# A change to a kernel

A Trainium2 kernel in raw Bass for eight cores. Each change is traced through the code before it is run; then its result is given, and at the end why.

## The inputs

The reference program's inputs, by name, type and shape, before any split over the cores:

~~~text
L0_attn_x: float32 [8, 512, 128]
L0_attn_Wq: float32 [128, 1024]
L0_attn_Wk: float32 [128, 1024]
L0_attn_Wv: float32 [128, 1024]
L0_attn_Wo: float32 [1024, 128]
L0_attn_rel_emb: float32 [32, 16]
L0_ffn_gate_w: float32 [2, 128]
L0_ffn_w1: float32 [2, 128, 512]
L0_ffn_b1: float32 [2, 512]
L0_ffn_w2: float32 [2, 512, 128]
L0_ffn_b2: float32 [2, 128]
L0_ffn_sw1: float32 [128, 512]
L0_ffn_sb1: float32 [512]
L0_ffn_sw2: float32 [512, 128]
L0_ffn_sb2: float32 [128]
L0_c: float32 [8, 128]
L0_wmod: float32 [128, 768]
~~~

## The kernel

This version passes the check below. Parts that the changes do not touch are left out, as marked.

~~~python
from contextlib import ExitStack
import numpy as np
import concourse.bass as bass
from concourse import mybir
F32 = mybir.dt.float32
F16 = mybir.dt.float16
BF16 = mybir.dt.bfloat16
ALU = mybir.AluOpType
ACT = mybir.ActivationFunctionType
AXX = mybir.AxisListType.X
CORES = 8
P = 128
S, D = 512, 128
H, DK = 16, 64
TPB = S // P
PAIRS = H // 2
RING = 3
HID, EXPERTS = 512, 3
HC = HID // P
CHUNKS = EXPERTS * HC
EPS = 1e-5
BUCKETS, EXACT = 32, 8
FAR = 91
BAND = 2 * FAR + P - 2
OFFS = 2 * (FAR + P - 2) + 1
M_ROW = DK
M_SCALE = 32.0
K_HI, Q_HI, K_LO, Q_LO = range(4)
FAR_ROW = M_ROW + 1
FAR_ROWS = 4 * TPB
B_ROWS = FAR_ROW + FAR_ROWS
HALF = H // 2
T_ID, T_HI, T_LO, T_HEAD = 0, P, P + 1, P + 2
T_C = T_HEAD + HALF
T_B1 = T_C + 1
T_B2 = T_B1 + 12
T_GATE = T_B2 + 3
T_REL = T_GATE + 2
T_COLS = T_REL + BUCKETS
PAIR_COLS = 4 * P
WQ, WK, WV, WO = 0, P, 2 * P, 3 * P
W1 = PAIRS * PAIR_COLS
# ... lines 43 to 48 stand in the diff
ACT_PARTS = ((0, 0), (0, 1))
# ... lines 50 to 55 stand in the diff
    return [kt for kt in range(TPB) if kt not in pool_lo_tiles(n, hh)]
def lo_count(tiles, n, hh):
    return sum(len(tiles(i, j)) for i in range(n + 1) for j in range(2) if (i, j) <= (n, hh))
def band_of(kt):
    first = P * kt - FAR + 1
    q0, q1 = max(0, first), min(S, first + BAND)
    return q0, q1, q0 - first
HALF_ORDER = ((0, 1, 2, 3), (1, 2, 3, 0))
HALF_TILES = [(half, hh, kt) for half in range(2) for hh in range(2) for kt in HALF_ORDER[half]]
def half_band(half, kt):
    q0, q1, c0 = band_of(kt)
    a, b = max(q0, half * S // 2), min(q1, (half + 1) * S // 2)
    return (a, b, c0 + a - q0) if a < b else None
def half_bands(j):
    return sum(half_band(half, kt) is not None for half, _, kt in HALF_TILES[:j + 1])
def bucket_of(n):
    a = abs(n)
    b = a if a < EXACT else EXACT + sum(a * a >= 64 * 2 ** j for j in range(1, EXACT))
    return b + (BUCKETS // 2 if n < 0 else 0)
def shape_constants():
    onehot = np.zeros((BUCKETS, OFFS), np.float32)
    for m in range(OFFS):
        onehot[bucket_of(OFFS // 2 - m), m] = 1
    select = np.zeros((BUCKETS, P), np.float32)
    masks = np.zeros((P, 2 + HALF), np.float32)
    indicator = np.zeros((P, S), np.float16)
    keyrows = np.zeros((1 + FAR_ROWS, S), np.float16)
# ... lines 83 to 97 left out
def adaln_program(nc, ins, consts, out):
    x_d = ins["x"].rearrange("(t p) d -> p t d", p=P)
# ... lines 100 to 103 left out
    with ctx:
        ctx.enter_context(nc.allow_non_contiguous_dma(reason="small transposed vectors"))
        def sb(name, shape, dt=F32):
            return ctx.enter_context(nc.sbuf_tensor(name, shape, dt))
        def sem(name):
            return ctx.enter_context(nc.semaphore(name))
        twin = [ctx.enter_context(nc.psum_tensor(f"twin{i}", [P, 2 * S], F32)) for i in range(4)]
        bank = [twin[i // 2][:, i % 2 * S:i % 2 * S + S] for i in range(8)]
# ... lines 112 to 116 left out
        w_raw = sb("w_raw", [P, WCOLS])
        wqk_hi = sb("wqk_hi", [P, PAIRS * 2 * P], F16)
        w2_hi = sb("w2_hi", [P, WCOLS - W2], F16)
        w_lo = sb("w_lo", [P, WCOLS], F16)
# ... lines 121 to 156 left out
        mod = sb("mod", [P, 6])
        gate_diag = sb("gate_diag", [P, 3 * P])
        out_rows = sb("out_rows", [P, 2 * P])
        wo_gated = sb("wo_gated", [P, 2 * P])
        gates = sb("gates", [P, 6])
        b2_sum = sb("b2_sum", [P, 2])
        b2g = sb("b2g", [P, 1])
        gate_step = sb("gate_step", [P, 1])
        ones = sb("ones", [P, P])
        idle = sb("idle", [P, S], BF16)
        gate32 = sb("gate32", [P, P])
        gate_hi = sb("gate_hi", [P, P], F16)
        gate_lo = sb("gate_lo", [P, P], F16)
        stats = sb("stats", [P, TPB * 6])
        mean_var = sb("mean_var", [P, TPB * 2])
        var_eps = sb("var_eps", [P, TPB])
        minus_half = sb("minus_half", [P, TPB])
        rstd = sb("rstd", [P, TPB])
        hid, hid_lo, xm = probs[:, 0:4 * S], probs_lo[:, 0:4 * S], probs_lo[:, 4 * S:8 * S]
        last_probs, last_lo = op_b[:, 0:16 * S].bitcast(F32), op_b[:, 16 * S:24 * S]
        (tables_in, buckets_in, x_in, wmod_in, wmod_rest_in, indicator_in, keyrows_in, max_keys_in, bias_out, far_out,
         far_in, stored) = map(sem, ("tables_in", "buckets_in", "x_in", "wmod_in", "wmod_rest_in", "indicator_in",
                                     "keyrows_in", "max_keys_in", "bias_out", "far_out", "far_in", "stored"))
        spread_a = [sem("spread_a0"), sem("spread_a1")]
        spread_b = [sem("spread_b0"), sem("spread_b1")]
        first_spread = sem("first_spread")
# ... lines 183 to 189 stand in the diff
            sem, ("exp_loaded", "silu", "mod_mm", "mod_out", "mod_ready"))
        rel_step, rel_turned, rel_mm, far_mm, bias_row = map(sem, ("rel_step", "rel_turned", "rel_mm", "far_mm", "bias_row"))
        far_step = sem("far_step")
        gates_ready, ffn_ready, gate_diff, gate_cast = sem("gates_ready"), sem("ffn_ready"), sem("gate_diff"), sem("gate_cast")
        wqk_hi_done, w_lo_pool = sem("wqk_hi_done"), sem("w_lo_pool")
        minus_filled, rest_done, qkv_lo_act = sem("minus_filled"), sem("rest_done"), sem("qkv_lo_act")
        proj_copied, qkv_lo_pool = sem("proj_copied"), sem("qkv_lo_pool")
        exp_band = sem("exp_band")
        ffn_hi_done, ffn_lo_done, hid_lo_pool = sem("ffn_hi_done"), sem("ffn_lo_done"), sem("hid_lo_pool")
        rows_copied, last_ctx_out, x_biased = sem("rows_copied"), sem("last_ctx_out"), sem("x_biased")
        ones_in_v, halves, idle_filled = sem("ones_in_v"), sem("halves"), sem("idle_filled")
        ln = [{k: sem(f"ln{ph}_{k}") for k in ("stats", "aggr", "eps", "rstd", "xn", "xT", "h32", "hi", "lo")}
              for ph in range(2)]
        (proj_done, scores_done, tops_done, top_done, topT_done, mrow_done, qkv_hi, qkv_lo, exp_done, band_done,
         lo_dve, lo_pool, pv_done, recip_done, norm_done, ctxT_done, ctx_out, wo_done) = map(
            sem, ("proj_done", "scores_done", "tops_done", "top_done", "topT_done", "mrow_done", "qkv_hi",
                  "qkv_lo", "exp_done", "band_done", "lo_dve", "lo_pool", "pv_done", "recip_done",
                  "norm_done", "ctxT_done", "ctx_out", "wo_done"))
        y_scaled = sem("y_scaled")
        diag_done, spread_gate, wo_ready = sem("diag_done"), sem("spread_gate"), sem("wo_ready")
        attn_out, resid, x_kept = sem("attn_out"), sem("resid"), sem("x_kept")
        gate_done, masked, up_done, hid_done, hid_lo_done, down_done, y_done = map(
            sem, ("gate_done", "masked", "up_done", "hid_done", "hid_lo_done", "down_done", "y_done"))
        block = ctx.enter_context(nc.Block())
        def st_bank(kt):
            return bank[kt % 2]
        PV, PROJ, TURN, WOUT = bank[4], bank[5], bank[6], bank[7]
        FIRST_BANKS = (bank[2], bank[3], TURN, bank[1])
# ... lines 218 to 222 left out
        def pv_bank(n, hh):
            return PROJ if n >= PAIRS - 2 and hh == 0 else PV
        LAST_PV = (PROJ, PV)
        RESID_BANKS = (bank[3], bank[2])
        GATE_BANK, MOE_BANKS = WOUT, (PV, TURN)
        UP_BANKS = (bank[0], bank[1], PROJ)
        LN_BANKS = ((bank[0], bank[1]), (PROJ, TURN))
        ROW_BANKS = (PROJ, TURN, TURN, TURN)
        LEFT, RIGHT = HALVES = slice(0, S // 2), slice(S // 2, S)
        LAST = PAIRS - 1
        def last_tile(hh, kt, a, b):
            return slice((hh * TPB + kt) * S + a, (hh * TPB + kt) * S + b)
# ... lines 235 to 242 left out
        PROJ_BANK = {(0, 1): PV, (1, 1): PV, (2, 1): PV}
        MOD_BANK, REL_BANK = bank[2], bank[3]
        def proj_bank(n, k):
            return PROJ_BANK.get((n, k), PROJ)
        def part(n, i):
            o = ((n % RING) * 4 + i) * S
            return slice(o, o + S)
# ... lines 250 to 272 left out
        def w_cols(n, part):
            o = n * PAIR_COLS + part
            return slice(o, o + P)
        def w_top(o, count=P):
            return w_raw[:, o:o + count].bitcast(BF16)[:, 1:2 * count:2]
# ... lines 278 to 284 left out
        def biases_in(queue, n):
            toeplitz = bass.AP(tensor=bias_scratch.tensor, offset=bias_scratch.offset + 2 * n * OFFS,
                               ap=[[1, P], [OFFS, 2], [1, BAND]])
            cols = slice(1 + 2 * n * BAND, 1 + 2 * (n + 1) * BAND)
            queue.dma_start(exp_bias[:, cols].rearrange("p (h c) -> p h c", h=2), toeplitz).then_inc(bias_in[n], 16)
        def row_tile(ph, t):
            return (x if ph == 0 else RESID_BANKS[2 * t // TPB])[:, t * P:t * P + P]
        @block.sync
        def _(sp):
            def load_pair(n, first=0, end=PAIR_COLS):
                cols = slice(n * PAIR_COLS + first, n * PAIR_COLS + end)
                sp.dma_start(w_raw[:, cols], ins["w"][:, cols]).then_inc(*pair_loaded(n, end - P))
            def key_rows(first, end, signal):
                sp.dma_start(op_b[M_ROW + first:M_ROW + end, :].rearrange("p (s c) -> p s c", c=2 * S)[:, :, S:2 * S],
                             consts["keyrows"][first:end, :].unsqueeze(1).to_broadcast([end - first, H, S])
                             ).then_inc(signal, 16)
            sp.dma_start(x[:, :].rearrange("p (t d) -> p t d", d=D), x_d).then_inc(x_in, 16)
            load_pair(0, 0, WV)
            sp.dma_start(buckets[:, :], consts["buckets"]).then_inc(buckets_in, 16)
            sp.dma_start(indicator[:, :], consts["indicator"]).then_inc(indicator_in, 16)
# ... lines 305 to 310 left out
            sp.dma_start(wmod[:, 2 * D:], ins["wmod"][:, 2 * D:]).then_inc(wmod_rest_in, 16)
            def max_row_in(rows, n, h):
                o = cols_b(n, h)
                return sp.dma_start(op_b[M_ROW:M_ROW + 1, o:o + S].rearrange("o (t c) -> o t c", c=P),
                                    rows[h * TPB:h * TPB + TPB, :])
            def max_rows_in(n):
                sp.wait_ge(mrow_done, n + 1)
                for h in range(n == 0, 2):
                    max_row_in(max_row, n, h).then_inc(mrow_in, 16)
            def spread_a_hi(n, h, signal):
                o, first = cols_a(n, h), part(n, K_HI).start
                sp.dma_start(op_a[0:DK, o:o + 2 * S], parts[h * DK:h * DK + DK, first:first + 2 * S]).then_inc(signal, 16)
            def spread_a_lo(n, h, signal):
                o, first = cols_a(n, h), part(n, K_HI).start
                source = parts[h * DK:h * DK + DK, first:first + 4 * S].rearrange("p (i c) -> p i c", c=S)
                sp.dma_start(op_a[DK:P, o:o + 2 * S].rearrange("p (i c) -> p i c", c=S),
                             source[:, K_HI:Q_LO + 1:Q_LO - K_HI, :]).then_inc(signal, 16)
            def spread_b_parts(n, h, signal):
                o, first = cols_b(n, h), part(n, Q_HI).start
                sp.dma_start(op_b[0:DK, o:o + 2 * S], parts[h * DK:h * DK + DK, first:first + 2 * S]).then_inc(signal, 16)
            def spread(n):
                sp.wait_ge(qkv_hi, nth(n, 1))
                for h in range(2):
                    spread_a_hi(n, h, spread_a[n % 2])
                sp.wait_ge(*lo_part_done(n, 0))
                for h in range(2):
                    spread_a_lo(n, h, spread_a[n % 2])
                sp.wait_ge(*lo_part_done(n, 1))
                for h in range(2):
                    spread_b_parts(n, h, spread_b[n % 2])
            sp.wait_ge(qkv_hi, nth(0, 1))
            spread_a_hi(0, 0, first_spread)
            sp.wait_ge(far_step, 8)
            sp.dma_start(far_scratch.rearrange("(g p) c -> p g c", g=2),
                         far_stage[:, :].rearrange("p (g c) -> p g c", g=2)).then_inc(far_out, 16)
            sp.wait_ge(bias_row, 1)
            sp.dma_start(bias_scratch, eb_row[:, :]).then_inc(bias_out, 16)
            spread_a_hi(0, 1, spread_a[0])
            sp.wait_ge(*lo_part_done(0, 0))
            spread_a_lo(0, 0, first_spread)
            sp.wait_ge(far_out, 16)
            sp.dma_start(op_b[FAR_ROW:B_ROWS, :].rearrange("p (s c) -> p s c", c=2 * S)[:, :, 0:S],
                         far_scratch.rearrange("(s p) c -> p s c", p=FAR_ROWS)).then_inc(far_in, 16)
            sp.wait_ge(*lo_part_done(0, 1))
            spread_b_parts(0, 0, first_spread)
            sp.wait_ge(first_mrow_done, 1)
            max_row_in(first_max_row, 0, 0).then_inc(first_mrow_in, 16)
            sp.wait_ge(bias_out, 16)
            biases_in(sp, 0)
            spread_a_lo(0, 1, spread_a[0])
            spread_b_parts(0, 1, spread_b[0])
            max_rows_in(0)
            spread(1)
            load_pair(4)
            for it in range(PAIRS):
                if it < LAST:
                    biases_in(sp, it + 1)
                if it + 5 < PAIRS:
                    load_pair(it + 5)
                if it < LAST:
# ... lines 371 to 380 stand in the diff
                sp.dma_start(out_d[:, tiles, :], x[:, HALVES[half]].rearrange("p (t d) -> p t d", d=D)).then_inc(stored, 16)
            sp.wait_ge(stored, 32)
        @block.gpsimd
        def _(pool):
            def inverse_std(ph, half):
                tiles = slice(2 * half, 2 * half + 2)
                pool.wait_ge(halves, 1)
                pool.wait_ge(ln[ph]["eps"], half + 1)
                pool.tensor_tensor(rstd[:, tiles], var_eps[:, tiles], minus_half[:, tiles],
                                   ALU.pow).then_inc(ln[ph]["rstd"], 1)
            def pair_weights_lo(n, first=0, end=PAIR_COLS):
                if first == 0:
                    pool.wait_ge(wqk_hi_done, n + 1)
                    o = n * PAIR_COLS
                    mm = pool.tensor_tensor(w_lo[:, o:o + WV], w_raw[:, o:o + WV], qk_hi(n, 0, 2), ALU.subtract)
                if end > WV:
                    pool.wait_ge(*pair_loaded(n, WV))
                    o = n * PAIR_COLS + WV
                    mm = pool.tensor_tensor(w_lo[:, o:o + P], w_raw[:, o:o + P], w_top(o), ALU.subtract)
                mm.then_inc(w_lo_pool, 1)
            def far_constants():
                both, lo, rows = far[:, 0:2], far[:, 2:4], far[:, 4:6]
                pool.wait_ge(far_step, 2)
                pool.tensor_copy(far_hi[:, :], both).then_inc(far_step, 1)
                pool.wait_ge(far_step, 3)
                pool.tensor_tensor(lo, both, far_hi[:, :], ALU.subtract).then_inc(far_step, 1)
                pool.tensor_scalar(rows, far_hi[:, :], part_hi, None, ALU.mult)
# ... lines 408 to 418 left out
                                       v_hi[:, o:o + 2 * TPB * VP].rearrange("p (a c) -> p a c", c=VP)[:, :, 0:DK],
                                       ALU.subtract).then_inc(qkv_lo_pool, 1)
                else:
                    pool.tensor_tensor(parts[:, part(n, LO_PART[k])], copy[:, :], parts[:, part(n, HI_PART[k])],
                                       ALU.subtract).then_inc(qkv_lo_pool, 1)
            pool.memset(v_hi[:, :].rearrange("p (a c) -> p a c", c=VP)[:, :, DK:VP], 1.0).then_inc(ones_in_v, 1)
            pool.memset(ones[:, :], 1.0)
            inverse_std(0, 0)
            inverse_std(0, 1)
            pair_weights_lo(0, 0, WV)
            pool.wait_ge(tables_in, 16)
            far_constants()
            pair_weights_lo(0, WV)
            pair_weights_lo(1)
            pair_weights_lo(2)
            lo_part(1, 1)
            def lower_parts(n, hh):
                for kt in pool_lo_tiles(n, hh):
                    o = (hh * TPB + kt) * S
                    pool.wait_ge(exp_done, 8 * n + 4 * hh + kt + 1)
                    pool.wait_ge(band_done, 8 * n + 4 * hh + kt + 1)
                    pool.tensor_tensor(probs_lo[:, o:o + S], probs[:, o:o + S],
                                       probs[:, o:o + S].bitcast(BF16)[:, 1:2 * S:2],
                                       ALU.subtract).then_inc(lo_pool, 1)
            def ffn_weights_lo(k):
                block = FFN_ORDER[k]
# ... lines 445 to 451 stand in the diff
                    top = w2_hi[:, o - W2:o - W2 + PAIR_COLS]
                pool.tensor_tensor(w_lo[:, cols], w_raw[:, cols], top, ALU.subtract).then_inc(ffn_lo_done, 1)
            def gate_difference():
                pool.tensor_tensor(gate_step[:, :], gateT[:, 1:2], gateT[:, 0:1], ALU.subtract).then_inc(gate_diff, 1)
                pool.tensor_tensor(b2_sum[:, 0:1], b2T[:, 0:1], b2T[:, 1:2], ALU.add)
                pool.drain()
                pool.tensor_tensor(b2_sum[:, 1:2], b2_sum[:, 0:1], b2T[:, 2:3], ALU.add)
            def expert_constants():
                pool.wait_ge(gate_cast, 2)
                pool.tensor_tensor(gate_lo[:, :], gate32[:, :], gate_hi[:, :], ALU.subtract)
                pool.wait_ge(gates_ready, 1)
                pool.tensor_scalar(b2g[:, :], gates[:, 1:2], b2_sum[:, 1:2], None, ALU.mult).then_inc(ffn_ready, 1)
            for it in range(LAST):
                if it == 4:
                    gate_difference()
                if it == LAST - 1:
                    expert_constants()
                lower_parts(it, 0)
                if it + 3 < PAIRS:
                    pair_weights_lo(it + 3)
                if it == LAST - 2:
                    ffn_weights_lo(0)
                if it == LAST - 1:
                    ffn_weights_lo(1)
                    ffn_weights_lo(2)
                lower_parts(it, 1)
            ffn_weights_lo(3)
            def last_lower_part(half, hh, i):
                kt = HALF_ORDER[half][i]
                j = HALF_TILES.index((half, hh, kt))
                cols = last_tile(hh, kt, half * S // 2, (half + 1) * S // 2)
                pool.wait_ge(exp_done, 8 * LAST + j + 1)
                pool.wait_ge(band_done, 8 * LAST + half_bands(j))
                pool.tensor_tensor(last_lo[:, cols], last_probs[:, cols],
                                   last_probs[:, cols].bitcast(BF16)[:, 1:S:2], ALU.subtract).then_inc(lo_pool, 1)
            def hidden_lo(j):
                o = (j % 4) * S
                if j >= 4:
                    pool.wait_ge(down_done, j - 3)
                pool.wait_ge(hid_done, j + 1)
                pool.tensor_tensor(hid_lo[:, o:o + S // 2], hid[:, o:o + S // 2],
                                   hid[:, o:o + S // 2].bitcast(BF16)[:, 1:S:2], ALU.subtract).then_inc(hid_lo_pool, 1)
            def residual_with_bias(half):
                pool.wait_ge(x_kept, half + 1)
                pool.wait_ge(rows_copied, 1)
                rows = x[:, HALVES[half]].rearrange("p (t d) -> p t d", d=D)
                pool.tensor_tensor(rows, rows, out_rows[:, P:2 * P].unsqueeze(1).to_broadcast([P, TPB // 2, D]),
                                   ALU.add).then_inc(x_biased, 1)
# ... lines 500 to 513 stand in the diff
            hidden_lo(11)
            residual_with_bias(1)
            hidden_lo(15)
            hidden_lo(19)
            hidden_lo(23)
        @block.scalar
        def _(act):
            act.dma_start(tables[:, :], ins["tables"]).then_inc(tables_in, 16)
            act.dma_start(wmod[:, 0:2 * D], ins["wmod"][:, 0:2 * D]).then_inc(wmod_in, 16)
            act.wait_ge(halves, 1)
            act.activation(cT[:, 2:3], minus_half[:, 0:1], ACT.Exp).then_inc(exp_loaded, 1)
            act.wait_ge(tables_in, 16)
            act.activation(cT[:, 1:2], tables[:, T_C:T_C + 1], ACT.Exp, scale=-1.0).then_inc(silu, 1)
            act.activation(minus_ident[:, :], ident, ACT.Copy, scale=-1.0).then_inc(minus_filled, 1)
            def qk_weights_hi(n):
                act.wait_ge(*pair_loaded(n, WQ))
                o = n * PAIR_COLS
# ... lines 531 to 537 stand in the diff
                s, psum = ln[ph], LN_BANKS[ph][half]
                act.wait_ge(s["xT"], half + 1)
                if ph == 0 and half == 1:
                    act.wait_ge(s["h32"], 1)
                if ph == 1:
                    act.wait_ge(s["xT"], 4)
                act.activation(hT_hi[:, HALVES[half]], psum[:, HALVES[half]], ACT.Identity,
                               bias=mod[:, shift:shift + 1], scale=mod[:, scale:scale + 1]).then_inc(s["hi"], 1)
            def modulate_tile_hi(t, shift, scale):
                s, rows = ln[1], slice(t * P, t * P + P)
                act.wait_ge(s["xT"], t + 1)
                if t == 1:
                    act.wait_ge(s["h32"], 1)
                act.activation(hT_hi[:, rows], ROW_BANKS[t][:, rows], ACT.Identity,
                               bias=mod[:, shift:shift + 1], scale=mod[:, scale:scale + 1]).then_inc(s["hi"], 1)
            qk_weights_hi(0)
            act.wait_ge(mod_ready, 1)
            modulate_hi(0, 0, 0, 1)
            modulate_hi(0, 1, 0, 1)
            def exponentials(n, hh, kts):
                for kt in kts:
                    if kt == 0 and n > 0:
                        act.wait_ge(pv_done, 2 * n - 1 + hh)
                        act.wait_ge(lo_dve, lo_count(dve_lo_tiles, n - 1, hh))
                        act.wait_ge(lo_pool, lo_count(pool_lo_tiles, n - 1, hh))
                    o = (hh * TPB + kt) * S
                    act.wait_ge(scores_done, 8 * n + 4 * hh + kt + 1)
                    q0, q1, _ = band_of(kt)
                    for a, b in ((0, q0), (q1, S)):
                        if a < b:
                            outside = act.activation(probs[:, o + a:o + b], st_bank(kt)[:, a:b], ACT.Exp)
                    outside.then_inc(exp_done, 1)
                    act.activation(st_bank(kt)[:, q0:q1], st_bank(kt)[:, q0:q1], ACT.Exp).then_inc(exp_band, 1)
# ... lines 571 to 593 left out
            def context_out(n):
                act.wait_ge(ctxT_done, n + 1)
                act.activation(ctxT[:, :], TURN[:, :], ACT.Copy).then_inc(ctx_out, 1)
# ... lines 597 to 604 left out
            act.activation(first_max_row[:, :], bank[0][0:TPB, 0:P], ACT.Copy,
                           scale=-1.0 / M_SCALE).then_inc(first_mrow_done, 1)
            pair_hi_part(1, 0)
            pair_hi_part(1, 1)
            max_rows_out(0)
            qk_weights_hi(2)
            copy_projection(1, 1)
            exponentials(0, 0, (0, 1))
            pair_hi_part(2, 0)
            exponentials(0, 0, (2,))
            pair_hi_part(2, 1)
            exponentials(0, 0, (3,))
            qk_weights_hi(3)
            act.wait_ge(ones_in_v, 1)
            v_hi_part(0)
            exponentials(0, 1, (0,))
            max_rows_out(1)
            exponentials(0, 1, (1,))
            v_hi_part(1)
            exponentials(0, 1, (2, 3))
            v_hi_part(2)
            for it in range(1, LAST):
                project = it + 2 < PAIRS
                exponentials(it, 0, (0, 1))
                if project:
                    pair_hi_part(it + 2, 0)
                if it + 3 < PAIRS:
                    qk_weights_hi(it + 3)
                if it == LAST - 1:
                    act.wait_ge(ffn_ready, 1)
# ... lines 635 to 650 stand in the diff
                    act.activation(gate32[:, :], ones[:, :], ACT.Copy, scale=gate_step[:, 0:1]).then_inc(gate_cast, 1)
                if 4 <= it < 7:
                    ffn_weights_hi(it - 4)
            def last_exponentials(half, hh, tiles):
                for kt in tiles:
                    j = HALF_TILES.index((half, hh, kt))
                    q0, q1 = half * S // 2, (half + 1) * S // 2
                    band = half_band(half, kt)
                    a, b = band[:2] if band else (q0, q0)
                    act.wait_ge(scores_done, 8 * LAST + j + 1)
                    for c, d in ((q0, a), (b, q1)):
                        if c < d:
                            outside = act.activation(last_probs[:, last_tile(hh, kt, c, d)], st_bank(j)[:, c:d], ACT.Exp)
                    outside.then_inc(exp_done, 1)
                    if band:
                        act.activation(st_bank(j)[:, a:b], st_bank(j)[:, a:b], ACT.Exp).then_inc(exp_band, 1)
            def last_context_out(half):
                act.wait_ge(ctxT_done, PAIRS + half)
                act.activation(last_ctxT[:, HALVES[half]], TURN[:, HALVES[half]], ACT.Copy).then_inc(last_ctx_out, 1)
            def keep_residual(half):
                act.wait_ge(ln[1]["xn"], 2 * half + 2)
                act.activation(x[:, HALVES[half]], RESID_BANKS[half][:, HALVES[half]], ACT.Copy).then_inc(x_kept, 1)
            act.wait_ge(pv_done, 2 * LAST - 1)
            last_exponentials(0, 0, HALF_ORDER[0])
            act.wait_ge(wo_ready, 1)
            act.activation(out_rows[:, :], TURN[:, P:3 * P], ACT.Copy).then_inc(rows_copied, 1)
            act.wait_ge(wo_done, PAIRS - 2)
# ... lines 678 to 680 left out
            context_out(LAST - 1)
# ... lines 682 to 705 left out
        @block.vector
        def _(dve):
# ... lines 708 to 721 left out
            def modulated_rows(ph, half, shift, scale):
# ... lines 723 to 726 left out
                psum, cols = LN_BANKS[ph][half], HALVES[half]
                dve.tensor_scalar(h32[:, cols], psum[:, cols], mod[:, scale:scale + 1], mod[:, shift:shift + 1],
                                  ALU.mult, ALU.add).then_inc(ln[ph]["h32"], 1)
            def modulated_tile(t, shift, scale):
                rows = slice(t * P, t * P + P)
# ... lines 732 to 807 left out
            def tops(n, t):
                if t == 0:
                    dve.wait_ge(topT_done, n)
                dve.wait_ge(tops_done, 8 * n + 2 * t + 2)
                dve.reduce_max(row_max[:, t:t + TPB + 1:TPB], s_twin(n, t)[:, :].rearrange("p (h c) -> p h c", c=S),
                               AXX).then_inc(top_done, 2)
# ... lines 814 to 827 left out
            def pair_lo_part(n, k):
                dve.wait_ge(qkv_hi, nth(n, k))
                dve.tensor_tensor(parts[:, part(n, LO_PART[k])], proj_bank(n, k)[:, :], parts[:, part(n, HI_PART[k])],
                                  ALU.subtract).then_inc(qkv_lo, 1)
# ... lines 832 to 838 left out
            def gate_out_weights():
# ... lines 840 to 842 left out
                weights = w_raw[:, (LAST - 1) * PAIR_COLS:(LAST + 1) * PAIR_COLS].rearrange("p (n c) -> p n c", n=2)
# ... lines 844 to 852 left out
            def normalise(n, hh, tiles=slice(0, TPB)):
# ... lines 854 to 863 left out
            pair_lo_part(1, 0)
            dve.wait_ge(mod_mm, 2)
            dve.tensor_copy(mod[:, 2:6], bank[1][:, 2:6]).then_inc(mod_out, 1)
            def scaled_context(n, hh):
                reciprocals(n, hh)
                normalise(n, hh)
            tops(1, 0)
            tops(1, 1)
            band(0, 0, 0)
            tops(1, 2)
            band(0, 0, 1)
            pair_lo_part(2, 0)
            band(0, 0, 2)
            tops(1, 3)
            band(0, 0, 3)
            pair_lo_part(2, 1)
            v_lo_part(0)
            band(0, 1, 0)
            tops(2, 0)
            band(0, 1, 1)
            v_lo_part(1)
            band(0, 1, 2)
            band(0, 1, 3)
            tops(2, 1)
            v_lo_part(2)
            for it in range(1, LAST - 1):
                scaled_context(it - 1, 0)
                if it == 3:
                    gates_from_mod()
                band(it, 0, 0)
                band(it, 0, 1)
# ... lines 895 to 905 stand in the diff
                v_lo_part(it + 2)
                band(it, 1, 3)
                tops(it + 2, 1)
            n = LAST - 1
            scaled_context(n - 1, 0)
            band(n, 0, 0)
# ... lines 912 to 919 stand in the diff
            lo(n, 1, TPB - 1)
            def last_band(half, hh, kt):
                j = HALF_TILES.index((half, hh, kt))
                if j == 0:
                    dve.wait_ge(bias_in[LAST], 16)
                q0, q1, c0 = half_band(half, kt)
                g2 = (2 * LAST + hh + 1) * BAND
                dve.wait_ge(exp_band, 8 * LAST + half_bands(j))
                dve.tensor_tensor(last_probs[:, last_tile(hh, kt, q0, q1)], st_bank(j)[:, q0:q1],
                                  exp_bias[:, g2 - c0:g2 - c0 - (q1 - q0):-1], ALU.mult).then_inc(band_done, 1)
            def last_lower_part(half, hh):
                kt = HALF_ORDER[half][TPB - 1]
                j = HALF_TILES.index((half, hh, kt))
                cols = last_tile(hh, kt, half * S // 2, (half + 1) * S // 2)
                dve.wait_ge(exp_done, 8 * LAST + j + 1)
                dve.tensor_tensor(last_lo[:, cols], last_probs[:, cols],
                                  last_probs[:, cols].bitcast(BF16)[:, 1:S:2], ALU.subtract).then_inc(lo_dve, 1)
            def last_scaled_context(half):
                pv = LAST_PV[half][:, 0:TPB * (DK + 1)].rearrange("p (t c) -> p t c", c=DK + 1)
                dve.wait_ge(pv_done, 2 * LAST + half + 1)
                dve.wait_ge(norm_done, 2 * LAST + half)
                dve.reciprocal(recip[:, :].unsqueeze(2), pv[:, :, DK:DK + 1]).then_inc(recip_done, 1)
                dve.wait_ge(recip_done, 2 * LAST + half + 1)
                dve.wait_ge(ctxT_done, LAST)
                rows = slice(half * TPB // 2, (half + 1) * TPB // 2)
                for hh in range(2):
                    own = slice(hh * TPB // 2, (hh + 1) * TPB // 2)
# ... lines 947 to 957 left out
            def mask(half, e, k):
                dve.wait_ge(gate_done, half + 1)
                o, cols = (2 * e + k) * S, HALVES[half]
                src = (hT_hi, hT_lo)[k]
                dve.scalar_tensor_tensor(xm[:, o + cols.start:o + cols.stop], GATE_BANK[:, cols], 0.0, src[:, cols],
# ... lines 963 to 1023 left out
        @block.tensor
        def _(pe):
            def keep_warm(o, count):
                for _ in range(count):
                    pe.matmul(o[:, :], idle[:, 0:P], idle[:, :], start=True, stop=True)
            pe.wait_ge(idle_filled, 1)
            keep_warm(PV, WARM_HEAD[0])
# ... lines 1031 to 1040 left out
            def modulation(i):
                o = MOD_BANK if i < 2 else bank[1]
# ... lines 1043 to 1045 left out
            keep_warm(PV, WARM_HEAD[1])
# ... lines 1047 to 1050 left out
            keep_warm(PV, WARM_HEAD[2])
# ... lines 1052 to 1055 left out
            keep_warm(PV, WARM_HEAD[3])
# ... lines 1057 to 1068 left out
            def v_passes(n, start):
                c = w_cols(n, WV)
                pe.wait_ge(*pair_split(n, WV))
                for t in range(TPB):
                    rows = slice(t * P, t * P + P)
# ... lines 1074 to 1078 left out
            def project(n, k):
                wait_bank(n, k)
                (v_passes(n, True) if k == 2 else q_or_k_passes(n, k, True)).then_inc(proj_done, 1)
# ... lines 1082 to 1099 left out
            def first_rough_scores(hh, t):
# ... lines 1101 to 1106 left out
                head, q = slice(hh * DK, hh * DK + DK), part(0, Q_HI).start + t * P
                pe.matmul(FIRST_BANKS[t][:, :], parts[head, q:q + P], parts[head, part(0, K_HI)],
                          start=True, stop=True).then_inc(tops_done, 1)
            def rough_scores(n, t):
# ... lines 1111 to 1119 left out
                for hh in range(2):
                    head = slice(hh * DK, hh * DK + DK)
                    pe.matmul(s_bank(n, t, hh)[:, :], parts[head, q:q + P], parts[head, part(n, K_HI)],
                              start=True, stop=True).then_inc(tops_done, 1)
            def scores(n, hh, kt):
                idx = 8 * n + 4 * hh + kt
                if idx >= 2:
                    pe.wait_ge(exp_done, idx - 1)
                    pe.wait_ge(band_done, idx - 1)
                if (n, hh, kt) == (0, 0, 0):
                    pe.wait_ge(first_spread, 3 * 16)
                elif kt == 0 and hh == (n == 0):
                    pe.wait_ge(*spread_a_done(n))
                if (n, hh, kt) == (0, 0, 1):
                    pe.wait_ge(mod_out, 1)
                a, b = cols_a(n, hh), cols_b(n, hh)
                keys, queries = op_a[:, a + kt * P:a + kt * P + P], op_a[:, a + S:a + 2 * S]
                pe.matmul(st_bank(kt)[:, :], keys, queries, start=True, stop=False)
                if kt == 0 and hh == 0:
                    if n == 0:
                        pe.wait_ge(first_mrow_in, 16)
                    else:
                        pe.wait_ge(*spread_b_done(n))
                        pe.wait_ge(mrow_in, 32 * n + 16)
                if (n, hh, kt) == (0, 1, 0):
                    pe.wait_ge(*spread_b_done(0))
                    pe.wait_ge(mrow_in, 16)
                keys, queries = op_b[0:B_ROWS, b + S + kt * P:b + S + kt * P + P], op_b[0:B_ROWS, b:b + S]
                pe.matmul(st_bank(kt)[:, :], keys, queries, start=False, stop=True).then_inc(scores_done, 1)
# ... lines 1149 to 1184 left out
            def last_scores(half, hh, kt):
                j = HALF_TILES.index((half, hh, kt))
                cols = HALVES[half]
# ... lines 1188 to 1196 left out
                pe.matmul(st_bank(j)[:, cols], op_a[:, a + kt * P:a + kt * P + P],
                          op_a[:, a + S + cols.start:a + S + cols.stop], start=True, stop=False)
# ... lines 1199 to 1201 left out
                pe.matmul(st_bank(j)[:, cols], op_b[0:B_ROWS, b + S + kt * P:b + S + kt * P + P],
                          op_b[0:B_ROWS, b + cols.start:b + cols.stop], start=False, stop=True).then_inc(scores_done, 1)
            def attend_last(half):
# ... lines 1205 to 1208 left out
                for hh in range(2):
                    for i, kt in enumerate(HALF_ORDER[half]):
# ... lines 1211 to 1213 left out
                        for t in range(TPB // 2):
                            o = (hh * TPB // 2 + t) * (DK + 1)
                            first = half * S // 2 + t * P
                            cols = last_tile(hh, kt, first, first + P)
                            p_hi = last_probs[:, cols].bitcast(BF16)[:, 1:2 * P:2]
# ... lines 1219 to 1221 left out
                            mm = pe.matmul(out_all, last_lo[:, cols], vh, start=False,
# ... lines 1223 to 1235 left out
            def out_product(n):
                o = n * PAIR_COLS + WO
                pe.wait_ge(ctx_out, n + 1)
                pe.matmul(WOUT[:, :], w_raw[:, o:o + P], ctxT[:, :], start=n == 0, stop=n == LAST - 2).then_inc(wo_done, 1)
            def token_product(n, half):
                source = ctxT if n < LAST else last_ctxT
                for t in range(half * TPB // 2, (half + 1) * TPB // 2):
                    cols = slice(t * P, t * P + P)
                    mm = pe.matmul(RESID_BANKS[half][:, cols], source[:, cols],
# ... lines 1245 to 1268 left out
            keep_warm(TURN, WARM_HEAD[4])
# ... lines 1270 to 1277 left out
            pe.transpose(bank[0][0:TPB, 0:P], row_max[:, 0:TPB], ident).then_inc(first_topT_done, 1)
# ... lines 1279 to 1281 left out
            project(1, 0)
            project(1, 1)
# ... lines 1284 to 1290 left out
            rough_scores(1, 0)
            pe.wait_ge(bias_row, 1)
            rough_scores(1, 1)
            keep_warm(bank[0], WARM_HEAD[5])
            pe.wait_ge(keyrows_in, 16)
            pe.wait_ge(max_keys_in, 16)
            pe.wait_ge(far_in, 16)
            scores(0, 0, 0)
            scores(0, 0, 1)
            rough_scores(1, 2)
            project(2, 0)
            scores(0, 0, 2)
            rough_scores(1, 3)
            project(2, 1)
            scores(0, 0, 3)
            project(0, 2)
            rough_scores(2, 0)
            scores(0, 1, 0)
            turn_tops(1)
            scores(0, 1, 1)
            project(1, 2)
            scores(0, 1, 2)
            rough_scores(2, 1)
            scores(0, 1, 3)
            attend(0, 0)
            project(2, 2)
            FRONT, BACK = range(TPB // 2), range(TPB // 2, TPB)
# ... lines 1318 to 1326 stand in the diff
                scores(it, 0, 2)
# ... lines 1328 to 1345 stand in the diff
                    rough_scores(it + 2, 1)
                attend(it, 0, BACK)
            pe.wait_ge(diag_done, 3)
            pe.wait_ge(ctx_out, LAST - 1)
            pe.matmul(TURN[:, 0:3 * P], ones[:, :], gate_diag[:, :], start=True, stop=True).then_inc(spread_gate, 1)
            last_scores(0, 0, 0)
            out_product(LAST - 2)
            last_scores(0, 0, 1)
            last_scores(0, 0, 2)
            attend(LAST - 1, 1, FRONT)
            last_scores(0, 0, 3)
            attend(LAST - 1, 1, BACK)
            keep_x(0)
            last_scores(0, 1, 0)
            last_scores(0, 1, 1)
            keep_x(1)
            add_attention(0)
            turn_context(LAST - 1)
            last_scores(0, 1, 2)
            last_scores(0, 1, 3)
            add_attention(1)
            pe.wait_ge(ctx_out, LAST)
            token_product(LAST - 1, 0)
            last_scores(1, 0, 1)
            last_scores(1, 0, 2)
            attend_last(0)
            last_scores(1, 0, 3)
            last_scores(1, 0, 0)
            token_product(LAST - 1, 1)
            turn_last_context(0)
            last_scores(1, 1, 1)
# ... lines 1377 to 1383 stand in the diff
                c, half = j % CHUNKS, j // CHUNKS
                cols = HALVES[half]
                e = (2, 0, 1)[c // HC]
                w = W1 + e * HID + (c % HC) * P
                if e == 2:
                    x_hi, x_lo = hT_hi[:, cols], hT_lo[:, cols]
                else:
                    x_hi, x_lo = (xm[:, (2 * e + k) * S + cols.start:(2 * e + k) * S + cols.stop] for k in range(2))
                    if c % HC == 0:
                        pe.wait_ge(masked, 4 * half + 2 * e + 2)
                hb = UP_BANKS[j % 3][:, 0:S // 2]
                if c % HC == 0 and half == 0:
                    pe.wait_ge(ffn_lo_done, 2 * c // HC + 1)
                if j == 2:
                    pe.wait_ge(ln[1]["h32"], 2)
                if j >= 3:
                    pe.wait_ge(hid_done, j - 2)
                if "hi" in passes:
                    pe.matmul(hb, w_top(w), x_hi, start=True, stop=False)
                    pe.matmul(hb, w_lo[:, w:w + P], x_hi, start=False, stop=False)
                if "lo" in passes:
                    pe.matmul(hb, w_top(w), x_lo, start=False, stop=True).then_inc(up_done, 1)
            def down(j):
                c, half = j % CHUNKS, j // CHUNKS
                e = (2, 0, 1)[c // HC]
                w = W2 + (e * HC + c % HC) * D
                o = (j % 4) * S
# ... lines 1411 to 1417 left out
                w_hi = w2_hi[:, w - W2:w - W2 + P]
# ... lines 1419 to 1428 left out
            def gate_passes(half, parts):
                cols = HALVES[half]
                if "hi" in parts:
                    pe.matmul(GATE_BANK[:, cols], gate_hi[:, :], hT_hi[:, cols], start=True, stop=False)
                    pe.matmul(GATE_BANK[:, cols], gate_lo[:, :], hT_hi[:, cols], start=False, stop=False)
                if "lo" in parts:
                    pe.matmul(GATE_BANK[:, cols], gate_hi[:, :], hT_lo[:, cols], start=False, stop=True).then_inc(gate_done, 1)
# ... lines 1436 to 1475 left out
def kernel(**inputs):
# ... lines 1477 to 1489 left out
    handles = {name: nc.dram_tensor(name, v.shape, mybir.dt.from_np(v.dtype), kind="ExternalInput").ap()
               for name, v in per_core[0].items()}
    ins = {name[3:]: h for name, h in handles.items() if name.startswith("in_")}
    consts = {name[6:]: h for name, h in handles.items() if name.startswith("const_")}
    out = nc.dram_tensor("out_y", (S, D), F32, kind="ExternalOutput").ap()
    adaln_program(nc, ins, consts, out)
    r = run_bass_kernel_spmd(nc, per_core, core_ids=list(range(CORES)))
    return np.stack([r.results[b]["out_y"] for b in range(CORES)])
~~~

## The check

Each version is built for the chip and then run in the instruction-level simulator with its race detector on. The run must end, and the outputs must be finite and agree with the reference within bounds. A version can fail by a data race, a semaphore race, a deadlock, NaN or inf, wrong values, a read of memory that it has not written, or a refusal by the build. The simulator fills memory that was never written with NaN and refuses most reads of bytes that still belong to an earlier tile. The race detector takes semaphore waits and drains, with what follows from them, as order. Queue order serves between TensorE's matmuls and transposes, except in the row-tile case below; on another engine it does not order a compute instruction's write after an earlier compute instruction's read, whatever the distance. It also counts as data races, when nothing orders them, two engines on one PSUM bank and 32-partition quadrant, reads included; two matmuls from different row tiles of one tiling mode into one bank and quadrant; and two Pool instructions in which different Q7 cores both read or both write the same 16 partitions, the cores being counted from each operand's start partition. A wait on an engine's compute instruction covers its earlier compute instructions. Most reads of SBUF or PSUM bytes last written under another tensor's name are refused, padding included.

## Change 1, to the kernel above

~~~diff
--- before.py
+++ after.py
@@ -43,6 +43,7 @@
 W2 = W1 + EXPERTS * HID
 WCOLS = W2 + EXPERTS * HC * D
 FFN_BLOCKS = (WCOLS - W1) // PAIR_COLS
+WARM_TAIL = (3, 2)
 WARM_HEAD = (11, 3, 2, 2, 4, 3)
 POOL_LO = ((0, 1, 2, 3), (0, 1, 2, 3))
 POOL_LO_BUT_LAST = ((0, 1, 2, 3), (0, 1, 2))
@@ -50,6 +51,7 @@
 POOL_PARTS = ((1, 1),)
 FFN_ORDER = (2, 5, 0, 3, 1, 4)
 POOL_HIDDEN = (7, 11, 15, 19, 23)
+FFN_LOADS = {1: (5,), 2: (2,), 3: (3,), 4: (0,), 5: (4, 1)}
 def pool_lo_tiles(n, hh):
     return {PAIRS - 2: POOL_LO_BUT_LAST}.get(n, POOL_LO)[hh]
 def dve_lo_tiles(n, hh):
@@ -183,7 +185,7 @@
         bias_in = [sem(f"bias_in{k}") for k in range(PAIRS)]
         w_in = [sem(f"w_in{k}") for k in range(PAIRS)]
         first_vo_in = sem("first_vo_in")
-        ffn_in = [sem("ffn_in0"), sem("ffn_in1")]
+        ffn_in = [sem(f"ffn_in{k}") for k in range(FFN_BLOCKS)]
         mrow_in = sem("mrow_in")
         first_topT_done, first_mrow_done, first_mrow_in = map(sem, ("first_topT_done", "first_mrow_done", "first_mrow_in"))
         exp_loaded, silu, mod_mm, mod_out, mod_ready = map(
@@ -371,10 +373,9 @@
                     max_rows_in(it + 1)
                 if it + 2 < PAIRS:
                     spread(it + 2)
-                if it == 1:
-                    sp.dma_start(w_raw[:, W1:W2], ins["w"][:, W1:W2]).then_inc(ffn_in[0], 16)
-                if it == 2:
-                    sp.dma_start(w_raw[:, W2:WCOLS], ins["w"][:, W2:WCOLS]).then_inc(ffn_in[1], 16)
+                for k in FFN_LOADS.get(it, ()):
+                    cols = slice(W1 + k * PAIR_COLS, W1 + (k + 1) * PAIR_COLS)
+                    sp.dma_start(w_raw[:, cols], ins["w"][:, cols]).then_inc(ffn_in[k], 16)
             for half in range(2):
                 tiles = slice(half * TPB // 2, (half + 1) * TPB // 2)
                 sp.wait_ge(y_done, half + 1)
@@ -445,7 +446,7 @@
                 o = W1 + block * PAIR_COLS
                 cols = slice(o, o + PAIR_COLS)
                 if o < W2:
-                    pool.wait_ge(ffn_in[0], 16)
+                    pool.wait_ge(ffn_in[block], 16)
                     top = w_top(o, PAIR_COLS)
                 else:
                     pool.wait_ge(ffn_hi_done, k // 2 + 1)
@@ -500,14 +501,13 @@
             for hh in range(2):
                 for i in range(TPB - 1):
                     last_lower_part(0, hh, i)
+                ffn_weights_lo(4 + hh)
             for i in range(TPB - 1):
                 last_lower_part(1, 0, i)
             last_lower_part(1, 1, 0)
             inverse_std(1, 0)
             last_lower_part(1, 1, 1)
             last_lower_part(1, 1, 2)
-            ffn_weights_lo(4)
-            ffn_weights_lo(5)
             inverse_std(1, 1)
             residual_with_bias(0)
             hidden_lo(7)
@@ -531,7 +531,7 @@
                 act.activation(qk_hi(n, 0, 2), w_raw[:, o:o + WV], ACT.Copy).then_inc(wqk_hi_done, 1)
             def ffn_weights_hi(k):
                 o = (FFN_ORDER[2 * k + 1] - FFN_BLOCKS // 2) * PAIR_COLS
-                act.wait_ge(ffn_in[1], 16)
+                act.wait_ge(ffn_in[FFN_ORDER[2 * k + 1]], 16)
                 act.activation(w2_hi[:, o:o + PAIR_COLS], w_raw[:, W2 + o:W2 + o + PAIR_COLS],
                                ACT.Copy).then_inc(ffn_hi_done, 1)
             def modulate_hi(ph, half, shift, scale):
@@ -635,16 +635,15 @@
                     for i, scale in enumerate((gates[:, 0:1], gates[:, 1:2], b2g[:, 0:1])):
                         act.activation(gate_diag[:, i * P:i * P + P], ident, ACT.Copy, scale=scale).then_inc(diag_done, 1)
                 exponentials(it, 0, (2, 3))
-                exponentials(it, 1, (0,))
                 if project:
                     pair_hi_part(it + 2, 1)
+                exponentials(it, 1, (0,))
                 max_rows_out(it + 1)
                 exponentials(it, 1, (1,))
-                context_out(it - 1)
-                exponentials(it, 1, (2,))
                 if project:
                     v_hi_part(it + 2)
-                exponentials(it, 1, (3,))
+                context_out(it - 1)
+                exponentials(it, 1, (2, 3))
                 if it == 5:
                     act.wait_ge(gate_diff, 1)
                     act.activation(gate_hi[:, :], ones[:, :], ACT.Copy, scale=gate_step[:, 0:1]).then_inc(gate_cast, 1)
@@ -895,11 +894,11 @@
                 tops(it + 1, 2)
                 pair_lo_part(it + 2, 0)
                 band(it, 0, 2)
+                tops(it + 1, 3)
                 band(it, 0, 3)
-                tops(it + 1, 3)
+                pair_lo_part(it + 2, 1)
                 scaled_context(it - 1, 1)
                 band(it, 1, 0)
-                pair_lo_part(it + 2, 1)
                 band(it, 1, 1)
                 tops(it + 2, 0)
                 band(it, 1, 2)
@@ -912,8 +911,8 @@
             band(n, 0, 1)
             tops(LAST, 2)
             band(n, 0, 2)
+            tops(LAST, 3)
             band(n, 0, 3)
-            tops(LAST, 3)
             scaled_context(n - 1, 1)
             for kt in range(TPB):
                 band(n, 1, kt)
@@ -1318,9 +1317,9 @@
             for it in range(1, LAST):
                 more = it + 2 < PAIRS
                 scores(it, 0, 0)
+                scores(it, 0, 1)
                 if it >= 2:
                     out_product(it - 2)
-                scores(it, 0, 1)
                 rough_scores(it + 1, 2)
                 if more:
                     project(it + 2, 0)
@@ -1328,18 +1327,18 @@
                 attend(it - 1, 1, FRONT)
                 scores(it, 0, 3)
                 rough_scores(it + 1, 3)
+                if more:
+                    project(it + 2, 1)
                 attend(it - 1, 1, BACK)
                 scores(it, 1, 0)
-                if more:
-                    project(it + 2, 1)
                 turn_tops(it + 1)
                 scores(it, 1, 1)
                 if more:
                     rough_scores(it + 2, 0)
+                if more:
+                    project(it + 2, 2)
                 turn_context(it - 1)
                 scores(it, 1, 2)
-                if more:
-                    project(it + 2, 2)
                 attend(it, 0, FRONT)
                 scores(it, 1, 3)
                 if more:
@@ -1377,7 +1376,9 @@
             last_scores(1, 1, 2)
             residual(0)
             last_scores(1, 1, 3)
+            keep_warm(PV, WARM_TAIL[0])
             last_scores(1, 1, 0)
+            keep_warm(PV, WARM_TAIL[1])
             turn_rows(1, 0)
             attend_last(1)
             def up(j, passes=("hi", "lo")):
~~~

### Trace

1. The hunks, in order.
 - (a) `WARM_TAIL = (3, 2)` is new.
 - (b) `FFN_LOADS` is new.
 - (c) `ffn_in` goes from two semaphores to `FFN_BLOCKS`.
 - (d) The two FFN loads on the sync queue become one load per 512-column block of `w_raw`.
 - (e) `ffn_weights_lo` waits on `ffn_in[block]`.
 - (f) `ffn_weights_lo(4)` and `(5)` move between Pool's last lower parts.
 - (g) `ffn_weights_hi` waits on its own block.
 - (h) ACT: `pair_hi_part(it+2,1)`, `v_hi_part` and `context_out` are reordered.
 - (i) DVE: `tops(it+1,3)` and `pair_lo_part(it+2,1)` come earlier, and the last pair's `tops(LAST,3)` does too.
 - (j) PE: `out_product`, `project(it+2,1)` and `project(it+2,2)` move.
 - (k) PE: two `keep_warm(PV, ...)` calls are added in the tail.

2. FFN blocks. W1 to WCOLS is 1536 + 1536 = 3072 columns, so `FFN_BLOCKS` = 6. `FFN_LOADS` names 5, 2, 3, 0, 4, 1: each block once, each semaphore reaching 16 once. Four more semaphores bring the printed total to well under 200, against the 256 on the core, of which some are reserved.

3. Does each reader wait for its own block? Pool with k = 0, 2, 4 takes blocks 2, 0, 1 and waits `ffn_in[block]`. With k = 1, 3, 5 it takes 5, 3, 4 and waits `ffn_hi_done` 1, 2, 3. ACT `ffn_weights_hi(0..2)` takes `FFN_ORDER[2k+1]` = 5, 3, 4 and waits on those indices. In `up`, c = 0 is e = 2, block 2, and waits `ffn_lo_done` 1; c = 4 is block 0, waiting 3; c = 8 is block 1, waiting 5. Pool's order k = 0..5 still matches, and every raw read follows from a Pool or ACT wait on that block.

4. Could these waits hang? ACT needs blocks 5, 3, 4 at the ends of its trips 4, 5, 6; the sync queue issues them in trips 1, 3, 5. Trip 5 follows `spread(7)`, which needs projections made in trip 5. Pool's k = 5 needs `ffn_hi_done` 3, from ACT trip 6, before `last_exponentials`. Pool reaches it only after lower parts that consume those exponentials. No cycle appears.

5. The moved Pool work writes `w_lo` columns of blocks 1 and 4; its neighbours write `last_lo`. The columns are disjoint and all operands start at partition 0, so each Q7 core stays on its own partitions.

6. The middle trip, it = 3. PE: scores (3,0,0), (3,0,1), `out_product(1)`, `rough_scores(4,2)`, `project(5,0)`, scores (3,0,2), attend(2,1) front, scores (3,0,3), `rough_scores(4,3)`, `project(5,1)`, attend back, scores (3,1,0), `turn_tops(4)`, scores (3,1,1), `rough_scores(5,0)`, `project(5,2)`, `turn_context(2)`, scores (3,1,2), and so on.
 `project(5,1)` reuses PROJ, so it needs ACT's part (5,0), issued after exponentials 0 and 1, and DVE's, issued after `tops(4,2)`. Both depend only on earlier PE work.
 ACT's `pair_hi_part(5,1)` comes after exponential (3,0,3), whose scores precede `project(5,1)`. Exponential (3,1,0) then waits `pv_done` 6, from attend(2,1), which PE issues before scores (3,1,0). No loop.

7. DVE in the same trip: band (0,2), `tops(4,3)`, band (0,3), `pair_lo_part(5,1)`, `scaled_context(2,1)`. `tops(4,3)` needs `rough_scores(4,3)`, which sits behind scores (3,0,3), index 27. That waits 26 for `exp_done` and `band_done`, so tile (0,1) suffices and band (0,3) is not needed. `pair_lo_part(5,1)` needs only ACT's part, shown reachable. Scores (3,1,0) needs band (0,2), already done. This closes.

8. V and TURN. `project(5,2)` needs both parts of (5,1): ACT's and DVE's precede. ACT then runs exponential (3,1,1), `v_hi_part(5)`, `context_out(2)`, in step with PE's scores (3,1,1), `project(5,2)`, `turn_context(2)`. `max_rows_out(4)` still precedes `context_out(2)`, as `turn_tops(4)` precedes `turn_context(2)`.

9. Do the counted semaphores keep their order? `proj_done`, `qkv_hi` and `qkv_lo` still advance part 0, part 1, V in each pair, so `nth` keeps its meaning for the trips.

10. Is an old slot overwritten too early? `RING` is 3, so `parts` of pair 5 reuses pair 2. The earlier `pair_hi_part(5,1)` follows exponential (3,0,3), hence `scores_done` for pair 3, hence PE's waits on pair 2's spreads. `spread(5)` shares parity semaphores with `spread(3)`; scores (3,0,0) has waited on both of those, and the sync queue's wait on `qkv_hi` follows that. Semaphore mixing is ordered.
 For `v_hi`, the slot map is left out; under a ring of three the reader is attend(2,1), covered by the `pv_done` wait in exponential (3,1,0).

11. `ctxT`: does `context_out(2)` overwrite before `out_product(1)` reads? `out_product(1)` still precedes `turn_context(2)` on PE, and ACT waits `ctxT_done` 3. A wait on that instruction covers PE's earlier ones.

12. The ends. At it = 1 no `out_product` runs and the prologue has done `project(2,2)`. At it = 6 `more` is false. `attend(6,0)` writes PROJ after scores (6,1,2), which needs band (6,1,0), behind `v_lo_part(7)` on DVE. `tops(LAST,3)` before band (6,0,3) closes by the argument of step 7.

13. The tail: is PV free when `keep_warm(PV, 3)` writes it? `pv_bank(6,1)` is PV, read by DVE's `normalise(6,1)`. PE has already passed `turn_context(LAST - 1)` and `pe.wait_ge(ctx_out, LAST)`. `context_out(6)` waits `ctxT_done` 7, and that transposed context includes head 1, so its transposes must follow the normalisation that read PV. The body of `turn_context` is left out; this rests on its consuming the normalised context. `attend_last(0)` is in PROJ; `MOE_BANKS` use comes later.

14. Can the warm results leak into `attend_last(1)`? `keep_warm` uses `start=True, stop=True` and leaves bits set over the bank. The Trainium skill's PSUM page says that a `first_mm` matmul clears the bits of the whole bank over the quadrants written; PV already held pair 6's sums, so the group needs its opening start in any case. That opening flag is among left-out lines. `idle` is a separate bf16 tensor behind `idle_filled`, and [128, 512] fp32 fits one bank.

15. Weighing. Nothing above leaves an access unordered, a wait unmet or a value stale. The riskiest new access is the tail write into PV, closed by the `ctx_out` wait through `turn_context(6)`; next is the earlier `project(it+2,1)`, whose inputs all come from earlier PE work. The forecast is a pass, with small doubt over `wait_bank` and the other left-out bodies.

Verdict before the run: it passes the check (chance of passing: 86 in 100).

### Result

The version passed the check. It also gave the right result on a Trainium2 chip.

## Why change 1 passed

A near version failed with a data race:

~~~text
PsumBankConflict: PSUM bank conflict (core 0): PE WRITE(twin0) and the earlier Activation WRITE(twin0) both use PSUM bank 0, partitions 0-31, and nothing orders them: the earlier instruction is Activation instruction #238 and engine PE is only synchronized with Activation instructions through #236.
Prior Instruction I-912 : ACT Activation out=[dt.float32@twin0_set+294:[[1024, 128], [1, 218]]] in=[dt.float32@twin0_set+294:[[1024, 128], [1, 218]], 0, 1, 0] func=ActivationFunctionType.Exp  update:S[exp_band]++1
[cut]
~~~

From that version to this one:

~~~diff
--- before.py
+++ after.py
@@ -44,5 +44,5 @@
 WCOLS = W2 + EXPERTS * HC * D
 FFN_BLOCKS = (WCOLS - W1) // PAIR_COLS
-WARM_TAIL = (4,)
+WARM_TAIL = (3, 2)
 WARM_HEAD = (11, 3, 2, 2, 4, 3)
 POOL_LO = ((0, 1, 2, 3), (0, 1, 2, 3))
@@ -1377,6 +1377,7 @@
             residual(0)
             last_scores(1, 1, 3)
+            keep_warm(PV, WARM_TAIL[0])
             last_scores(1, 1, 0)
-            keep_warm(bank[0], WARM_TAIL[0])
+            keep_warm(PV, WARM_TAIL[1])
             turn_rows(1, 0)
             attend_last(1)
~~~

The place that could most easily have broken is the pair of added warm-up calls, because a warm matmul writes a whole PSUM bank over all partitions. The near version had `keep_warm(bank[0], WARM_TAIL[0])` right after `last_scores(1, 1, 0)`. Its message names a PE write to twin0, bank 0, against ACT's in-place `Exp` of 218 columns from column 294, updating `exp_band`. That is the `act.activation(st_bank(j)[:, a:b], ...)` of a last-pair band. Columns 294 to 511 are those of `half_band(1, 3)`, and by `HALF_ORDER[1]` they belong to tiles (1, 0, 3), j = 10, and (1, 1, 3), j = 14, both even, so `st_bank(j)` is bank 0. `last_scores(1, 1, 3)` has already rewritten that bank after the first, so the tile is (1, 1, 3). PE was synchronized with ACT only through #236, and the exponential is #238. By the message, PE and ACT on one bank and quadrant need an order.

This version writes `PV` (bank 4) instead. Its previous tenant is pair 6, head 1: `pv_bank` gives PROJ only for head 0, and `LAST_PV` puts half 0 in PROJ. DVE must have read PV before `turn_context(LAST - 1)` can finish, and PE has passed `pe.wait_ge(ctx_out, LAST)` before the tail; the body of `turn_context` is left out. The next tenant, `attend_last(1)`, follows on PE. The near run shows that the choice of bank matters here.

The trace in hindsight. The forecast was right. Step 13 decided it: it asked who last used PV and closed on `pe.wait_ge(ctx_out, LAST)`, while admitting that `turn_context` is left out. Step 12 holds for both parts of `attend(6,0)`: `FRONT` directly follows scores (6,1,2), and `BACK` comes later still, after scores (6,1,3). Step 15 is too wide where it says of `project(it+2,1)` that its "inputs all come from earlier PE work": its weights come from the sync queue's `load_pair`, and ACT and Pool split them. What steps 6 and 7 show is only that the parts which free PROJ need no later PE work. Steps 10 and 14 rest on left-out lines (the `v_hi` slots, the opening flag of `attend_last`), as does the closing doubt over `wait_bank`. The pass settles the simulator's side of these; the chip run gave the right result too.

To carry over. When a filler matmul is added beside live work, name the bank's last reader or writer on every other engine and find the wait already passed on PE that covers it; a score bank still being exponentiated in place by ACT is not free.
